# A change to a kernel

A Trainium2 kernel in raw Bass. Each change is traced through the code before it is run; then its result is given, and at the end why.

## The inputs

From the reference program:

~~~python
kernel_name = 'mk_conv_preact_d1_conv_nchw128_846b3b'
_drawn_inputs = setup_inputs
def setup_inputs(seed: int = 0):
    np.random.seed(seed)
    _w = jnp.asarray
    def _rec_inputs():
        import jax
        import jax.numpy as jnp
        _gk = jax.random.key(seed)
        x = -0.0001142 + 0.9999 * jax.random.normal(jax.random.fold_in(_gk, 1), (64, 128, 36, 100), jnp.float32)
        return x
    x = _rec_inputs()
    def _L0_conv_setup():
        import jax, jax.numpy as jnp
        import numpy as np
        B, C, H, W = (64, 128, 36, 100)
        KSZ = 9
        PAD = 4
        key = jax.random.key(seed)
        k1, k2 = jax.random.split(key, 2)
        x = jax.random.normal(k1, (B, C, H, W), dtype=jnp.float32)
        kernel = jax.random.normal(k2, (C, KSZ, 1, C), dtype=jnp.float32) * 0.02
        bias = jnp.zeros((C,), dtype=jnp.float32)
        return {'x': x, 'kernel': kernel, 'bias': bias}
    _L0_conv_all = _L0_conv_setup()
    _L0_conv_in = {k: v for k, v in _L0_conv_all.items() if k in ('kernel', 'bias', )}
    del _L0_conv_all
    return {
        "x": x,
        "L0_conv_kernel": _L0_conv_in["kernel"],
        "L0_conv_bias": _L0_conv_in["bias"],
    }
def setup_inputs(seed=0):
    import zlib
    import numpy as np
    out = dict(_drawn_inputs(seed))
    spreads = {'L0_conv_bias': (0.0, 0.1)}
    factors = {}
    for name, (base, spread) in spreads.items():
        noise = np.random.default_rng([zlib.crc32(name.encode()), seed]).standard_normal(out[name].shape)
        drawn = base * np.exp(spread * noise) if base else spread * noise
        out[name] = jnp.asarray(drawn.astype(out[name].dtype))
    for name, factor in factors.items():
        out[name] = (out[name] * factor).astype(out[name].dtype)
    return out
~~~

## The kernel

This version passes the check below.

~~~python
import concourse.bass as bass
from concourse import mybir
from contextlib import ExitStack
def conv_scan_kernel(nc: bass.Bass, x: bass.AP, taps: bass.AP, bias: bass.AP, out: bass.AP):
    f32 = mybir.dt.float32
    ALU = mybir.AluOpType
    ACT = mybir.ActivationFunctionType
    IMAGES, C, H, W = x.shape
    TAPS = taps.shape[1]
    PAD = TAPS // 2
    NORM_GROUP = 4
    EPS = 1e-5
    CHAINS = (0, 1)
    G = 8
    GROUPS = IMAGES // (len(CHAINS) * G)
    ROWS = GROUPS * H
    M = 3
    BLOCKS = TAPS // M
    STREAMS = 2 * M - 1
    U = W // M + 1
    K = U
    S = G * K
    PLANE = S + 2
    R = 3
    CHUNKS = H // R
    ALL_CHUNKS = GROUPS * CHUNKS
    XS, NS = 3, 2
    HALF = H // 2 * W
    PIECES = 4
    PIECE = HALF // PIECES
    SLOTS, FIRST_SLOTS = 4, 7
    BN = 2 * PIECES * 6
    AGGREGATE, MEANS, VARIANCES, SCALES = 29, 30, 31, 32
    LANES = (0, 1)
    LEAD = 2
    STEPS = ROWS + LEAD
    MIDDLE = G // 2
    HALVES = ((0, MIDDLE), (MIDDLE, G))
    def work(lane, step):
        if step < LEAD:
            return (0, step) + HALVES[lane]
        if step < ROWS:
            return (lane, step - LEAD * lane, 0, G)
        return (1, step - LEAD) + HALVES[lane]
    def step_of(c, n):
        return n + LEAD * c
    def sources(lane, step):
        c, n, lo, hi = work(lane, step)
        if n % H == 0:
            return []
        return [(s, max(lo, a), min(hi, b)) for s in LANES for sc, sn, a, b in [work(s, step - 1)]
                if sc == c and max(lo, a) < min(hi, b)]
    def readers(lane, step):
        return [r for r in LANES if step + 1 < STEPS and lane in [s for s, _, _ in sources(r, step + 1)]]
    def before_next_group(c, step):
        g, r = divmod(step - LEAD * c, H)
        return (g, r) if g + 1 < GROUPS else None
    readings = {step: [] for step in range(STEPS)}
    def read_from(c, g, first):
        step = first
        for j in range(2 * G):
            for squares in (False, True):
                while len(readings[step]) == (3 if step < H and step % R == 1 else 2):
                    step += 1
                readings[step].append((c, g, j, squares))
    read_from(0, 1, LEAD + 1)
    read_from(1, 1, LEAD + 1)
    for g in range(2, GROUPS):
        read_from(1, g, H * (g - 1) - 4)
        read_from(0, g, H * (g - 1) + AGGREGATE - 2 * G)
    def norm_part(c, k, at):
        if c == 0 and k == 1:
            return (0, G) if at == R - 1 else (0, 0)
        return ((0, 3), (3, 6), (6, 8))[at]
    x_view = x.rearrange("b c h w -> c b (h w)")
    out_view = out.rearrange("b c h w -> c b (h w)")
    def first_image(c, g):
        return (c * GROUPS + g) * G
    ctx = ExitStack()
    with ctx:
        def sb(name, shape, dt=f32):
            return ctx.enter_context(nc.sbuf_tensor(name, shape, dt))
        def sem(name):
            return ctx.enter_context(nc.semaphore(name))
        def per_chain(make, name):
            return [make(f"{name}{c}") for c in CHAINS]
        def per_lane(make, name):
            return [make(f"{name}{lane}") for lane in LANES]
        xr = per_chain(lambda n: sb(n, [C, XS, G, R * W]), "xr")
        xn = per_chain(lambda n: sb(n, [C, NS, R, M, S]), "xn")
        positive = per_lane(lambda n: sb(n, [C, G, W]), "positive")
        z = per_lane(lambda n: sb(n, [C, 7 * PLANE]), "z")
        e = per_lane(lambda n: sb(n, [C, M, S]), "e")
        middle = per_lane(lambda n: sb(n, [C, 2, S]), "middle")
        ends = per_lane(lambda n: sb(n, [C, 2, S]), "ends")
        plus_one = per_lane(lambda n: sb(n, [C, G, U]), "plus_one")
        part = per_lane(lambda n: sb(n, [C, 2, G, U]), "part")
        w = sb("w", [C, STREAMS, BLOCKS, C])
        bias_col = sb("bias_col", [C, 1])
        stat_in = sb("stat_in", [C, SLOTS, HALF])
        bn = sb("bn", [C, G, BN])
        mean_var = per_chain(lambda n: sb(n, [C, G, 2]), "mean_var")
        minus_base = per_chain(lambda n: sb(n, [C, G]), "minus_base")
        sums = per_chain(lambda n: sb(n, [C, 2, 2, G]), "sums")
        sum_work = per_chain(lambda n: sb(n, [C, 5, G]), "sum_work")
        unused = sb("unused", [C, 2, HALF], mybir.dt.bfloat16)
        stat = per_chain(lambda n: sb(n, [C, 6, G]), "stat")
        norm = per_chain(lambda n: sb(n, [C, 2, 2, G]), "norm")
        group_mean = sb("group_mean", [C, C])
        warm = sb("warm", [C, 1])
        def bank(name):
            return ctx.enter_context(nc.psum_tensor(name, [C, 512], f32))
        one_ps = bank("one_ps")
        minus_ps = bank("minus_ps")
        y_ps = per_lane(lambda n: ctx.enter_context(nc.psum_tensor(n, [C, M, 512], f32)), "y_ps")
        mean_ps, variance_ps = one_ps[:, 0:G], one_ps[:, G:2 * G]
        spare = xr[1][:, XS - 1, :, :].rearrange("p g n -> p (g n)")
        w_raw = spare[:, 0:TAPS * C].rearrange("p (t j o) -> p j t o", t=BLOCKS, j=M)
        w_work = spare[:, TAPS * C:TAPS * C + 2 * BLOCKS * C].rearrange("p (i t o) -> p i t o", i=2, t=BLOCKS)
        weights_loaded = sem("weights_loaded")
        x_loaded = [[sem(f"x_loaded{c}_{s}") for s in range(XS)] for c in CHAINS]
        x_stored = [[sem(f"x_stored{c}_{s}") for s in range(XS)] for c in CHAINS]
        stat_loaded = [sem(f"stat_loaded{s}") for s in range(FIRST_SLOTS)]
        stat_taken = [sem(f"stat_taken{s}") for s in range(FIRST_SLOTS)]
        sum_taken = sem("sum_taken")
        mask_cleared = sem("mask_cleared")
        mask_ready = sem("mask_ready")
        pads_cleared = sem("pads_cleared")
        rows_cleared = sem("rows_cleared")
        weights_step = sem("weights_step")
        planes_written = sem("planes_written")
        one_done = per_lane(sem, "one_done")
        one_taken = per_lane(sem, "one_taken")
        minus_done = per_lane(sem, "minus_done")
        ends_done = per_lane(sem, "ends_done")
        part_ready = per_lane(sem, "part_ready")
        y02_ready = per_lane(sem, "y02_ready")
        y1_ready = per_lane(sem, "y1_ready")
        q_ready = per_lane(sem, "q_ready")
        e_ready = per_lane(sem, "e_ready")
        f_ready = per_lane(sem, "f_ready")
        middle_ready = per_lane(sem, "middle_ready")
        e2_ready = per_lane(sem, "e2_ready")
        ends_ready = per_lane(sem, "ends_ready")
        plane0_read = per_lane(sem, "plane0_read")
        positive_ready = per_lane(sem, "positive_ready")
        row_final = per_lane(sem, "row_final")
        norm_ready = per_chain(sem, "norm_ready")
        first_normalised = sem("first_normalised")
        first_norm_ready = sem("first_norm_ready")
        base_taken = per_chain(sem, "base_taken")
        sums_step = per_chain(sem, "sums_step")
        stats_step = per_chain(sem, "stats_step")
        mean_in = per_chain(sem, "mean_in")
        mean_out = per_chain(sem, "mean_out")
        var_in = per_chain(sem, "var_in")
        var_out = per_chain(sem, "var_out")
        var_eps = per_chain(sem, "var_eps")
        root_ready = per_chain(sem, "root_ready")
        warmed = sem("warmed")
        block = ctx.enter_context(nc.Block())
        def x_row(c, n, lo, hi):
            k, r = divmod(n, R)
            return xr[c][:, k % XS, lo:hi, r * W:(r + 1) * W]
        def xn_row(c, n, lo, hi):
            k, r = divmod(n, R)
            return xn[c][:, k % NS, r, :, K * lo:K * hi]
        D = (PLANE, 2 * PLANE, 1, PLANE + 1, 2 * PLANE + 1)
        F2, F1 = 3 * PLANE, 4 * PLANE
        def plane(lane, at, lo, hi):
            return z[lane][:, at + K * lo:at + K * hi]
        def planes(lane, first, second, lo, hi):
            apart, at = second - first, first + K * lo
            return z[lane][:, at:at + 2 * apart].rearrange("p (i n) -> p i n", n=apart)[:, :, 0:K * (hi - lo)]
        def planes3(lane, lo, hi):
            return z[lane][:, 1:1 + M * PLANE].rearrange("p (m n) -> p m n", n=PLANE)[:, :, K * lo:K * hi]
        def by_image(a):
            return a.rearrange("p (g k) -> p g k", k=K)
        def image_planes(c, k, b):
            rows = xr[c][:, k % XS, b, :].rearrange("p (r w) -> p r w", w=W)
            at = K * b
            return ((rows[:, :, 0:W:M], xn[c][:, k % NS, :, 0, at:at + U]),
                    (rows[:, :, 1:W].rearrange("p r (k m) -> p r m k", m=M)[:, :, 0:2, :],
                     xn[c][:, k % NS, :, 1:M, at:at + U - 1]))
        FIRST_NORM = ((0, 2), (4, 6))
        FIRST_NORM_1 = (0, 4)
        half_slot, half_use = {}, {}
        uses = [0] * FIRST_SLOTS
        CHUNK_OF_SLOT = {SLOTS: (0, 1), SLOTS + 1: (0, 2), SLOTS + 2: (1, 1)}
        def half_in(slot):
            if slot < SLOTS:
                return stat_in[:, slot, :]
            c, k = CHUNK_OF_SLOT[slot]
            return xr[c][:, k, :, :].rearrange("p g n -> p (g n)")[:, 0:HALF]
        def place_half(c, g, j, slot):
            half_slot[c, g, j] = slot
            half_use[c, g, j] = uses[slot]
            uses[slot] += 1
        FIRST_ORDER = list(range(2 * G - 4)) + [2 * G - 4, 2 * G - 2, 2 * G - 3, 2 * G - 1]
        for c in CHAINS:
            for i, j in enumerate(FIRST_ORDER):
                place_half(c, 0, j, (2 * G * c + i) % FIRST_SLOTS)
        first_uses = list(uses)
        for c in CHAINS:
            for g in range(1, GROUPS):
                for j in range(2 * G):
                    place_half(c, g, j, 2 * c + j % 2)
        def summed(c, g):
            return range(G) if g else range(0, G, 2)
        def summed_before(c, g):
            return sum(len(summed(c, i)) for i in range(g))
        STAT_STEPS = 8
        SUM_STEPS = 3
        WEIGHT_STEPS = 6
        @block.sync
        def _(sp):
            def load_half(c, g, j):
                slot, use = half_slot[c, g, j], half_use[c, g, j]
                b, half = divmod(j, 2)
                if use:
                    sp.wait_ge(stat_taken[slot], use)
                sp.dma_start(
                    half_in(slot),
                    x_view[:, first_image(c, g) + b, half * HALF:(half + 1) * HALF],
                ).then_inc(stat_loaded[slot], 16)
            def load(c, k):
                g, part = divmod(k, CHUNKS)
                if k >= XS:
                    sp.wait_ge(x_stored[c][k % XS], 16 * (k // XS))
                sp.dma_start(
                    xr[c][:, k % XS, :, :],
                    x_view[:, first_image(c, g):first_image(c, g) + G, part * R * W:(part + 1) * R * W],
                ).then_inc(x_loaded[c][k % XS], 16)
            def store(c, k):
                g, part = divmod(k, CHUNKS)
                last = {}
                for n in range(R * k, R * (k + 1)):
                    for lane in LANES:
                        if work(lane, step_of(c, n))[0] == c:
                            last[lane] = step_of(c, n)
                for lane in last:
                    sp.wait_ge(row_final[lane], last[lane] + 1)
                sp.dma_start(
                    out_view[:, first_image(c, g):first_image(c, g) + G, part * R * W:(part + 1) * R * W],
                    xr[c][:, k % XS, :, :],
                ).then_inc(x_stored[c][k % XS], 16)
            for j in range(FIRST_SLOTS):
                load_half(0, 0, j)
            sp.dma_start(spare[:, 0:TAPS * C], taps.rearrange("c k one o -> c (k one o)")).then_inc(weights_loaded, 16)
            sp.dma_start(bias_col[:, :], bias.rearrange("(c one) -> c one", one=1)).then_inc(weights_loaded, 16)
            for c in CHAINS:
                for j in FIRST_ORDER[FIRST_SLOTS if c == 0 else 0:-4]:
                    load_half(c, 0, j)
                load(c, 0)
                for j in FIRST_ORDER[-4:]:
                    load_half(c, 0, j)
            for slot in range(SLOTS, FIRST_SLOTS):
                c, k = CHUNK_OF_SLOT[slot]
                sp.wait_ge(stat_taken[slot], first_uses[slot])
                load(c, k)
                if slot == SLOTS:
                    for j in range(2):
                        load_half(0, 1, j)
            sp.wait_ge(weights_step, WEIGHT_STEPS)
            load(1, XS - 1)
            for j in range(2):
                load_half(1, 1, j)
            for step in range(STEPS):
                for c, g, j, squares in readings[step]:
                    if squares and j + 2 < 2 * G:
                        load_half(c, g, j + 2)
                for c in CHAINS:
                    at = before_next_group(c, step)
                    if at and at[1] == AGGREGATE and at[0] + 2 < GROUPS:
                        for j in range(2):
                            load_half(c, at[0] + 2, j)
                for c in CHAINS:
                    k, part = divmod(step - LEAD * c, R)
                    if part == 0 and 0 < k <= ALL_CHUNKS:
                        store(c, k - 1)
                    if part == R - 2 and 0 < k <= ALL_CHUNKS - XS:
                        load(c, k - 1 + XS)
            g, part = divmod(ALL_CHUNKS - 1, CHUNKS)
            for r in range(R):
                step = step_of(1, R * (ALL_CHUNKS - 1) + r)
                for lane in LANES:
                    if work(lane, step)[0] == 1:
                        sp.wait_ge(row_final[lane], step + 1)
                first = (part * R + r) * W
                sp.dma_start(
                    out_view[:, first_image(1, g):first_image(1, g) + G, first:first + W],
                    x_row(1, R * (ALL_CHUNKS - 1) + r, 0, G),
                ).then_inc(x_stored[1][(ALL_CHUNKS - 1) % XS], 16)
            for c in CHAINS:
                for s in range(XS):
                    count = len(range(s, ALL_CHUNKS, XS))
                    if c == 1 and s == (ALL_CHUNKS - 1) % XS:
                        count += R - 1
                    sp.wait_ge(x_stored[c][s], 16 * count)
        @block.gpsimd
        def _(pool):
            nc.gpsimd.memset(group_mean[:, :], 1.0 / NORM_GROUP).then_inc(mask_cleared, 1)
            blocks = group_mean[:, :].rearrange("p (a b) -> p a b", b=NORM_GROUP)
            pool.wait_ge(mask_cleared, 1)
            nc.gpsimd.affine_select(out=blocks, in_=blocks, compare_op=ALU.is_ge, fill=0.0, base=0,
                                    pattern=[[-NORM_GROUP, C // NORM_GROUP], [0, NORM_GROUP]],
                                    channel_multiplier=1).then_inc(mask_cleared, 1)
            pool.wait_ge(mask_cleared, 2)
            nc.gpsimd.affine_select(out=blocks, in_=blocks, compare_op=ALU.is_ge, fill=0.0,
                                    base=NORM_GROUP - 1,
                                    pattern=[[NORM_GROUP, C // NORM_GROUP], [0, NORM_GROUP]],
                                    channel_multiplier=-1).then_inc(mask_ready, 1)
            for c in CHAINS:
                nc.gpsimd.memset(xn[c][:, :, :, :, :], 0.0).then_inc(rows_cleared, 1)
            def final(lane, step):
                c, n, lo, hi = work(lane, step)
                pool.wait_ge(positive_ready[lane], step + 1)
                if step + 1 < STEPS:
                    pool.wait_ge(ends_ready[1] if lane else middle_ready[1], step + 2)
                nc.gpsimd.tensor_tensor(x_row(c, n, lo, hi), positive[lane][:, lo:hi, :], x_row(c, n, lo, hi),
                                        ALU.add).then_inc(row_final[lane], 1)
            for step in range(STEPS):
                for lane in LANES:
                    final(lane, step)
        @block.tensor
        def _(pe):
            def products(bank, weight, moving, start=False, stop=False):
                return nc.tensor.matmul(bank, weight, moving, start=start, stop=stop,
                                        skip_group_check=True)
            def blocks_of(bank, i, stream, images, first, end, onto=False):
                for t in (1, 0, 2):
                    lo, hi = max(first, 1 - t), min(end, U + 1 - t)
                    last = products(by_image(bank[:, 0:S])[:, images, lo - first:hi - first], w[:, i, t, :],
                                    by_image(stream)[:, images, lo + t - 1:hi + t - 1],
                                    not onto and t == 1, t == BLOCKS - 1)
                return last
            def middle_products(lane, step):
                _, _, lo, hi = work(lane, step)
                other, other_step = 1 - lane, step if lane else step - 1
                pe.wait_ge(e_ready[lane], step + 1)
                if step:
                    pe.wait_ge(plane0_read[lane], step)
                blocks_of(y_ps[lane][:, 0, :], 3, e[lane][:, 1, :], slice(lo, hi), 0, U)
                pe.wait_ge(middle_ready[lane], step + 1)
                if other_step >= 0:
                    pe.wait_ge(one_taken[other], other_step + 1)
                blocks_of(one_ps, 1, middle[lane][:, 0, :], slice(lo, hi), 0, U).then_inc(one_done[lane], 1)
                if other_step >= 0:
                    pe.wait_ge(part_ready[other], 2 * other_step + 2)
                blocks_of(minus_ps, 2, middle[lane][:, 1, :], slice(lo, hi), 0, U).then_inc(minus_done[lane], 1)
            def end_products(lane, step):
                _, _, lo, hi = work(lane, step)
                pe.wait_ge(y02_ready[lane], step + 1)
                pe.wait_ge(ends_ready[lane], step + 1)
                blocks_of(y_ps[lane][:, 2, :], 0, ends[lane][:, 0, :], slice(lo, hi), 1, U, onto=True)
                blocks_of(y_ps[lane][:, 1, :], 4, ends[lane][:, 1, :], slice(lo, hi), 0, U - 1,
                          onto=True).then_inc(ends_done[lane], 1)
            def average_means(c, g):
                pe.wait_ge(mean_in[c], g + 1)
                nc.tensor.matmul(mean_ps, group_mean[:, :], mean_var[c][:, :, 0],
                                 start=True, stop=True).then_inc(mean_out[c], 1)
            def average_variances(c, g):
                pe.wait_ge(var_in[c], g + 1)
                nc.tensor.matmul(variance_ps, group_mean[:, :], stat[c][:, 1, :],
                                 start=True, stop=True).then_inc(var_out[c], 1)
            def averages(step):
                for c in CHAINS:
                    at = before_next_group(c, step)
                    if at and at[1] in (MEANS, VARIANCES):
                        pe.wait_ge(one_taken[1], step + 1)
                        if at[1] == MEANS:
                            average_means(c, at[0] + 1)
                        else:
                            average_variances(c, at[0] + 1)
            def averages_read(step):
                for c in CHAINS:
                    at = before_next_group(c, step)
                    if at and at[1] == MEANS:
                        pe.wait_ge(var_in[c], at[0] + 2)
                    if at and at[1] == VARIANCES:
                        pe.wait_ge(var_eps[c], at[0] + 2)
            def stay_warm(count):
                for _ in range(count):
                    products(one_ps[:, 0:512], w[:, 0, 0, :], w[:, 0:2, 0:2, :], start=True, stop=True)
            pe.wait_ge(pads_cleared, 1)
            for lane in LANES:
                for j in range(1, M):
                    last = products(y_ps[lane][:, j, :], z[lane][:, 0:C], z[lane][:, 0:512], start=True, stop=True)
            last.then_inc(planes_written, 1)
            pe.wait_ge(mask_ready, 1)
            pe.wait_ge(weights_step, WEIGHT_STEPS)
            average_means(0, 0)
            average_variances(0, 0)
            pe.wait_ge(var_eps[0], 1)
            stay_warm(3)
            def first_averages_1():
                pe.wait_ge(one_taken[1], LEAD)
                average_means(1, 0)
                average_variances(1, 0)
                pe.wait_ge(var_eps[1], 1)
            for step in range(STEPS):
                if step == LEAD:
                    first_averages_1()
                middle_products(0, step)
                middle_products(1, step)
                averages(step)
                for lane in LANES:
                    end_products(lane, step)
                averages_read(step)
        @block.scalar
        def _(act):
            def normalise(c, k, first, end):
                g = k // CHUNKS
                if first == 0 and (c or k):
                    act.wait_ge(x_loaded[c][k % XS], 16 * (k // XS + 1))
                    act.wait_ge(stats_step[c], STAT_STEPS * (g + 1))
                    if k >= NS:
                        for lane in LANES:
                            act.wait_ge(q_ready[lane], step_of(c, R * (k - NS + 1) - 1) + 1)
                for b in range(first, end):
                    for rows, rows_n in image_planes(c, k, b):
                        last = nc.scalar.activation(rows_n, rows, ACT.Identity,
                                                    scale=norm[c][:, g % 2, 0, b:b + 1],
                                                    bias=norm[c][:, g % 2, 1, b:b + 1])
                if end == G:
                    last.then_inc(norm_ready[c], 1)
                return last
            def take_one(lane, step):
                _, _, lo, hi = work(lane, step)
                act.wait_ge(one_done[lane], step + 1)
                if step:
                    act.wait_ge(part_ready[lane], 2 * step)
                nc.scalar.activation(plus_one[lane][:, lo:hi, :], by_image(one_ps[:, 0:S])[:, lo:hi, 0:U],
                                     ACT.Identity, bias=bias_col[:, 0:1]).then_inc(one_taken[lane], 1)
            def positive_part(lane, step):
                _, _, lo, hi = work(lane, step)
                for reader in readers(lane, step):
                    act.wait_ge(q_ready[reader], step + 2)
                if not readers(lane, step):
                    act.wait_ge(ends_done[lane], step + 1)
                    act.wait_ge(y1_ready[lane], step + 1)
                if step:
                    act.wait_ge(row_final[lane], step)
                nc.scalar.activation(positive[lane][:, lo:hi, 0:W:M],
                                     by_image(y_ps[lane][:, 0, 0:S])[:, lo:hi, 0:U],
                                     ACT.Relu).then_inc(plane0_read[lane], 1)
                nc.scalar.activation(
                    positive[lane][:, lo:hi, 1:W].rearrange("p g (k m) -> p m g k", m=M)[:, 0:2, :, :],
                    y_ps[lane][:, 1:M, 0:S].rearrange("p m (g k) -> p m g k", k=K)[:, :, lo:hi, 0:U - 1],
                    ACT.Relu).then_inc(positive_ready[lane], 1)
            taken = []
            def take_sum(c, g, j):
                b, half = divmod(j, 2)
                slot, use = half_slot[c, g, j], half_use[c, g, j]
                if g and j == 0:
                    act.wait_ge(mean_in[c], g)
                act.wait_ge(stat_loaded[slot], 16 * (use + 1))
                if half == 0:
                    nc.scalar.activation(minus_base[c][:, b:b + 1], half_in(slot)[:, 0:1], ACT.Copy,
                                         scale=-1.0).then_inc(base_taken[c], 1)
                    act.wait_ge(base_taken[c], summed_before(c, g) + summed(c, g).index(b) + 1)
                if taken:
                    act.wait_ge(sum_taken, len(taken))
                nc.scalar.activation(unused[:, 0, :], half_in(slot), ACT.Identity,
                                     bias=minus_base[c][:, b:b + 1],
                                     accum_out=sums[c][:, 0, half, b:b + 1]).then_inc(sum_taken, 1)
            def take_square_sum(c, g, j):
                b, half = divmod(j, 2)
                slot, use = half_slot[c, g, j], half_use[c, g, j]
                if taken:
                    act.wait_ge(stat_taken[taken[-1][0]], taken[-1][1] + 1)
                nc.scalar.activation(unused[:, 1, :], half_in(slot), ACT.Square,
                                     bias=minus_base[c][:, b:b + 1],
                                     accum_out=sums[c][:, 1, half, b:b + 1]).then_inc(stat_taken[slot], 1)
                taken.append((slot, use))
            def roots(c, g):
                act.wait_ge(var_eps[c], g + 1)
                nc.scalar.activation(stat[c][:, 3, :], stat[c][:, 2, :], ACT.Sqrt).then_inc(root_ready[c], 1)
            def read(c, g, j, squares):
                if squares:
                    take_square_sum(c, g, j)
                else:
                    take_sum(c, g, j)
            def normalised_in(step):
                early, mid, late = [], [], []
                for c in CHAINS:
                    k, at = divmod(step - LEAD * c, R)
                    if not 0 <= k < ALL_CHUNKS - 1:
                        continue
                    first, end = norm_part(c, k + 1, at)
                    if step >= ROWS:
                        mid.append((c, k + 1, first, end))
                    elif c == 0:
                        early.append((c, k + 1, first, min(first + 1, end)))
                        mid.append((c, k + 1, first + 1, end))
                    else:
                        split = first + (at == R - 1)
                        mid.append((c, k + 1, first, split))
                        late.append((c, k + 1, split, end))
                return [[part for part in parts if part[2] < part[3]] for parts in (early, mid, late)]
            def take_half(c, j):
                take_sum(c, 0, j)
                take_square_sum(c, 0, j)
            act.wait_ge(warmed, 1)
            nc.scalar.activation(warm[:, 0:1], warm[:, 0:1], ACT.Sqrt)
            halves_1 = [2 * b + half for b in summed(1, 0) for half in range(2)]
            for b in summed(0, 0):
                for half in range(2):
                    take_half(0, 2 * b + half)
            take_half(1, halves_1[0])
            roots(0, 0)
            act.wait_ge(rows_cleared, len(CHAINS))
            act.wait_ge(x_loaded[0][0], 16)
            act.wait_ge(stats_step[0], STAT_STEPS)
            for first, end in FIRST_NORM:
                normalise(0, 0, first, end).then_inc(first_norm_ready, 1)
            act.wait_ge(weights_loaded, 32)
            take_half(1, halves_1[1])
            take_half(1, halves_1[2])
            take_one(0, 0)
            take_one(1, 0)
            take_half(1, halves_1[3])
            take_half(1, halves_1[4])
            positive_part(0, 0)
            positive_part(1, 0)
            take_half(1, halves_1[5])
            take_one(0, 1)
            take_one(1, 1)
            take_half(1, halves_1[6])
            take_half(1, halves_1[7])
            positive_part(0, 1)
            positive_part(1, 1)
            roots(1, 0)
            normalise(1, 0, *FIRST_NORM_1).then_inc(first_norm_ready, 1)
            for step in range(LEAD, STEPS):
                early, mid, late = normalised_in(step)
                take_one(0, step)
                for c in CHAINS:
                    at = before_next_group(c, step)
                    if at and at[1] == SCALES:
                        roots(c, at[0] + 1)
                for reading in readings[step][:1]:
                    read(*reading)
                for part in early:
                    normalise(*part)
                take_one(1, step)
                for reading in readings[step][1:2]:
                    read(*reading)
                for part in mid:
                    normalise(*part)
                positive_part(0, step)
                for part in late:
                    normalise(*part)
                for reading in readings[step][2:]:
                    read(*reading)
                positive_part(1, step)
        @block.vector
        def _(dve):
            def clear(a):
                return nc.vector.memset(a, 0.0)
            clear(warm[:, :]).then_inc(warmed, 1)
            for lane in LANES:
                clear(z[lane][:, :])
                last = clear(y_ps[lane][:, 0, :])
            last.then_inc(pads_cleared, 1)
            def take_pieces(c, j, first=0, end=PIECES):
                b, half = divmod(j, 2)
                slot, use = half_slot[c, 0, j], half_use[c, 0, j]
                if first == 0:
                    dve.wait_ge(stat_loaded[slot], 16 * (use + 1))
                for at in range(first, end):
                    i = 6 * (half * PIECES + at)
                    last = nc.vector.bn_stats(bn[:, b, i:i + 6],
                                              half_in(slot)[:, at * PIECE:(at + 1) * PIECE])
                if end == PIECES:
                    last.then_inc(stat_taken[slot], 1)
            def channel_stats(c, g, end=True):
                images, count = summed(c, g), H * W
                of = slice(images.start, images.stop, images.step)
                base = SUM_STEPS * g
                total, mean, square = sum_work[c][:, 0:2, of], sum_work[c][:, 2, of], sum_work[c][:, 3, of]
                last = 2 * images[-1] + 1
                dve.wait_ge(stat_taken[half_slot[c, g, last]], half_use[c, g, last] + 1)
                nc.vector.tensor_tensor(total, sums[c][:, :, 0, of], sums[c][:, :, 1, of],
                                        ALU.add).then_inc(sums_step[c], 1)
                dve.wait_ge(sums_step[c], base + 1)
                nc.vector.tensor_scalar(mean, total[:, 0, :], 1.0 / count, None, ALU.mult).then_inc(sums_step[c], 1)
                dve.wait_ge(sums_step[c], base + 2)
                nc.vector.tensor_tensor(square, mean, mean, ALU.mult).then_inc(sums_step[c], 1)
                nc.vector.tensor_tensor(mean_var[c][:, of, 0], mean, minus_base[c][:, of], ALU.subtract)
                dve.wait_ge(sums_step[c], base + 3)
                last = nc.vector.scalar_tensor_tensor(mean_var[c][:, of, 1], total[:, 1, :], 1.0 / count, square,
                                                      ALU.mult, ALU.subtract)
                if end:
                    last.then_inc(mean_in[c], 1)
            def group_variance(c, g):
                base = STAT_STEPS * g
                dve.wait_ge(mean_out[c], g + 1)
                nc.vector.tensor_tensor(stat[c][:, 4, :], mean_var[c][:, :, 0], mean_ps,
                                        ALU.subtract).then_inc(stats_step[c], 1)
                nc.vector.tensor_scalar(stat[c][:, 0, :], mean_ps, -1.0, None, ALU.mult)
                dve.wait_ge(stats_step[c], base + 1)
                nc.vector.tensor_tensor(stat[c][:, 5, :], stat[c][:, 4, :], stat[c][:, 4, :],
                                        ALU.mult).then_inc(stats_step[c], 1)
                dve.wait_ge(stats_step[c], base + 2)
                nc.vector.tensor_tensor(stat[c][:, 1, :], stat[c][:, 5, :], mean_var[c][:, :, 1],
                                        ALU.add).then_inc(var_in[c], 1)
            def variance_eps(c, g):
                dve.wait_ge(var_out[c], g + 1)
                nc.vector.tensor_scalar(stat[c][:, 2, :], variance_ps, EPS, None,
                                        ALU.add).then_inc(var_eps[c], 1)
            def scale_and_shift(c, g):
                base = STAT_STEPS * g
                scale, shift = norm[c][:, g % 2, 0, :], norm[c][:, g % 2, 1, :]
                dve.wait_ge(root_ready[c], g + 1)
                nc.vector.reciprocal(stat[c][:, 4, :], stat[c][:, 3, :]).then_inc(stats_step[c], 1)
                dve.wait_ge(stats_step[c], base + 3)
                nc.vector.tensor_tensor(stat[c][:, 5, :], stat[c][:, 4, :], stat[c][:, 4, :],
                                        ALU.mult).then_inc(stats_step[c], 1)
                dve.wait_ge(stats_step[c], base + 4)
                nc.vector.tensor_tensor(stat[c][:, 3, :], stat[c][:, 5, :], stat[c][:, 2, :],
                                        ALU.mult).then_inc(stats_step[c], 1)
                dve.wait_ge(stats_step[c], base + 5)
                nc.vector.tensor_scalar(stat[c][:, 5, :], stat[c][:, 3, :], -0.5, 1.5, ALU.mult,
                                        ALU.add).then_inc(stats_step[c], 1)
                dve.wait_ge(stats_step[c], base + 6)
                nc.vector.tensor_tensor(scale, stat[c][:, 4, :], stat[c][:, 5, :],
                                        ALU.mult).then_inc(stats_step[c], 1)
                dve.wait_ge(stats_step[c], base + 7)
                nc.vector.tensor_tensor(shift, stat[c][:, 0, :], scale, ALU.mult).then_inc(stats_step[c], 1)
            def outer_outputs(lane, step):
                _, _, lo, hi = work(lane, step)
                one, minus = plus_one[lane][:, lo:hi, :], by_image(minus_ps[:, 0:S])[:, lo:hi, 0:U]
                t1, t2 = part[lane][:, 0, lo:hi, :], part[lane][:, 1, lo:hi, :]
                two, y_1, y_2 = (by_image(y_ps[lane][:, j, 0:S])[:, lo:hi, :] for j in range(M))
                dve.wait_ge(one_taken[lane], step + 1)
                dve.wait_ge(minus_done[lane], step + 1)
                if step:
                    dve.wait_ge(y1_ready[lane], step)
                nc.vector.tensor_tensor(t1, one, minus, ALU.add).then_inc(part_ready[lane], 1)
                nc.vector.tensor_tensor(t2, one, minus, ALU.subtract).then_inc(part_ready[lane], 1)
                dve.wait_ge(part_ready[lane], 2 * step + 1)
                if step:
                    dve.wait_ge(positive_ready[lane], step)
                nc.vector.scalar_tensor_tensor(y_1[:, :, 0:U - 1], two[:, :, 0:U - 1], 4.0, t1[:, :, 0:U - 1],
                                               ALU.mult, ALU.add)
                nc.vector.tensor_tensor(y_2[:, :, 0:U - 1], t1[:, :, 1:U], two[:, :, 1:U],
                                        ALU.add).then_inc(y02_ready[lane], 1)
            def inner_outputs(lane, step):
                _, _, lo, hi = work(lane, step)
                two = by_image(y_ps[lane][:, 0, 0:S])[:, lo:hi, 0:U]
                dve.wait_ge(part_ready[lane], 2 * step + 2)
                dve.wait_ge(y02_ready[lane], step + 1)
                nc.vector.scalar_tensor_tensor(two, two, 2.0, part[lane][:, 1, lo:hi, :], ALU.mult,
                                               ALU.add).then_inc(y1_ready[lane], 1)
            def input_row(lane, step):
                c, n, lo, hi = work(lane, step)
                if n >= R:
                    dve.wait_ge(norm_ready[c], n // R)
                if step:
                    dve.wait_ge(ends_ready[lane], step)
                if n % H == 0:
                    last = nc.vector.tensor_copy(planes3(lane, lo, hi), xn_row(c, n, lo, hi))
                for source, a, b in sources(lane, step):
                    dve.wait_ge(ends_done[source], step)
                    dve.wait_ge(y1_ready[source], step)
                    last = nc.vector.scalar_tensor_tensor(planes3(lane, a, b), y_ps[source][:, :, K * a:K * b], 0.0,
                                                          xn_row(c, n, a, b), ALU.max, ALU.add)
                last.then_inc(q_ready[lane], 1)
            def first_streams(lane, step):
                _, _, lo, hi = work(lane, step)
                at = slice(K * lo, K * hi)
                shape = [C, 2, K * (hi - lo)]
                dve.wait_ge(q_ready[lane], step + 1)
                nc.vector.tensor_tensor(e[lane][:, 0:2, at], planes(lane, D[0], D[1], lo, hi),
                                        planes(lane, D[2], D[3], lo, hi), ALU.subtract).then_inc(e_ready[lane], 1)
                nc.vector.tensor_tensor(planes(lane, F2, F1, lo, hi),
                                        plane(lane, D[2], lo, hi)[:, None, :].to_broadcast(shape),
                                        planes(lane, D[3], D[1], lo, hi), ALU.subtract).then_inc(f_ready[lane], 1)
            def last_streams(lane, step):
                _, _, lo, hi = work(lane, step)
                at = slice(K * lo, K * hi)
                shape = [C, 2, K * (hi - lo)]
                dve.wait_ge(f_ready[lane], step + 1)
                nc.vector.scalar_tensor_tensor(middle[lane][:, :, at], planes(lane, D[1], F1, lo, hi), 2.0,
                                               plane(lane, F2, lo, hi)[:, None, :].to_broadcast(shape),
                                               ALU.mult, ALU.add).then_inc(middle_ready[lane], 1)
            def last_difference(lane, step):
                _, _, lo, hi = work(lane, step)
                nc.vector.tensor_tensor(e[lane][:, 2, K * lo:K * hi], plane(lane, D[2], lo, hi),
                                        plane(lane, D[4], lo, hi), ALU.subtract).then_inc(e2_ready[lane], 1)
            def end_streams(lane, step):
                _, _, lo, hi = work(lane, step)
                at = slice(K * lo, K * hi)
                dve.wait_ge(e2_ready[lane], step + 1)
                nc.vector.scalar_tensor_tensor(ends[lane][:, :, at], e[lane][:, 0:2, at], 2.0, e[lane][:, 1:3, at],
                                               ALU.mult, ALU.subtract).then_inc(ends_ready[lane], 1)
            def small_statistics(c, step):
                at = before_next_group(c, step)
                if at and at[1] == AGGREGATE:
                    channel_stats(c, at[0] + 1)
                if at and at[1] == MEANS:
                    group_variance(c, at[0] + 1)
                if at and at[1] == VARIANCES:
                    variance_eps(c, at[0] + 1)
                if at and at[1] == SCALES:
                    scale_and_shift(c, at[0] + 1)
            def make_weights():
                a0, a1, a2 = (w_raw[:, j, :, :] for j in range(M))
                outer, mixed = w_work[:, 0, :, :], w_work[:, 1, :, :]
                dve.wait_ge(weights_loaded, 32)
                nc.vector.tensor_tensor(outer, a0, a2, ALU.add).then_inc(weights_step, 1)
                nc.vector.scalar_tensor_tensor(mixed, a2, 4.0, a0, ALU.mult, ALU.add).then_inc(weights_step, 1)
                nc.vector.tensor_scalar(w[:, 0, :, :], a0, 0.5, None, ALU.mult)
                nc.vector.tensor_copy(w[:, 4, :, :], a2)
                dve.wait_ge(weights_step, 2)
                nc.vector.tensor_tensor(w[:, 1, :, :], outer, a1, ALU.add).then_inc(weights_step, 1)
                nc.vector.tensor_tensor(w[:, 2, :, :], outer, a1, ALU.subtract).then_inc(weights_step, 1)
                nc.vector.scalar_tensor_tensor(w[:, 3, :, :], a1, 2.0, mixed, ALU.mult,
                                               ALU.add).then_inc(weights_step, 1)
                dve.wait_ge(weights_step, 5)
                nc.vector.tensor_scalar(w[:, 1, :, :], w[:, 1, :, :], 0.5, None, ALU.mult)
                nc.vector.tensor_scalar(w[:, 2, :, :], w[:, 2, :, :], 1.0 / 6.0, None, ALU.mult)
                nc.vector.tensor_scalar(w[:, 3, :, :], w[:, 3, :, :], -1.0 / 6.0, None,
                                        ALU.mult).then_inc(weights_step, 1)
            def put_together(c, images):
                dve.drain()
                for image in images:
                    last = nc.vector.bn_aggr(mean_var[c][:, image, :], bn[:, image, :])
                return last
            def normalise_first(c, images):
                for b in images:
                    for rows, rows_n in image_planes(c, 0, b):
                        last = nc.vector.tensor_scalar(rows_n, rows, norm[c][:, 0, 0, b:b + 1],
                                                       norm[c][:, 0, 1, b:b + 1], ALU.mult, ALU.add)
                last.then_inc(first_normalised, 1)
            def row_begins(lane, step):
                input_row(lane, step)
                first_streams(lane, step)
                last_streams(lane, step)
            def row_ends(step):
                outer_outputs(0, step)
                inner_outputs(0, step)
                last_difference(0, step)
                last_difference(1, step)
                end_streams(0, step)
                end_streams(1, step)
                outer_outputs(1, step)
                inner_outputs(1, step)
                for c in CHAINS:
                    small_statistics(c, step)
            pieced = [[b for b in range(G) if b not in summed(c, 0)] for c in CHAINS]
            for b in pieced[0]:
                take_pieces(0, 2 * b)
                if b == pieced[0][-1]:
                    put_together(0, pieced[0][:-1])
                take_pieces(0, 2 * b + 1)
                if b == pieced[0][0]:
                    make_weights()
            channel_stats(0, 0, end=False)
            put_together(0, pieced[0][-1:]).then_inc(mean_in[0], 1)
            halves_1 = [2 * b + half for b in pieced[1] for half in range(2)]
            group_variance(0, 0)
            variance_eps(0, 0)
            take_pieces(1, halves_1[0], 0, 2)
            scale_and_shift(0, 0)
            dve.wait_ge(rows_cleared, len(CHAINS))
            dve.wait_ge(x_loaded[0][0], 16)
            dve.wait_ge(stats_step[0], STAT_STEPS)
            for lane in LANES:
                normalise_first(0, range(FIRST_NORM[lane][1], HALVES[lane][1]))
            dve.wait_ge(planes_written, 1)
            for lane in LANES:
                dve.wait_ge(first_normalised, lane + 1)
                dve.wait_ge(first_norm_ready, lane + 1)
                row_begins(lane, 0)
            take_pieces(1, halves_1[0], 2, PIECES)
            take_pieces(1, halves_1[1])
            row_ends(0)
            for lane in LANES:
                row_begins(lane, 1)
            for j in halves_1[2:4]:
                take_pieces(1, j)
            row_ends(1)
            for j in halves_1[4:7]:
                take_pieces(1, j)
            put_together(1, pieced[1][:-1])
            take_pieces(1, halves_1[7])
            channel_stats(1, 0, end=False)
            put_together(1, pieced[1][-1:]).then_inc(mean_in[1], 1)
            input_row(0, LEAD)
            group_variance(1, 0)
            first_streams(0, LEAD)
            variance_eps(1, 0)
            last_streams(0, LEAD)
            scale_and_shift(1, 0)
            dve.wait_ge(x_loaded[1][0], 16)
            dve.wait_ge(stats_step[1], STAT_STEPS)
            normalise_first(1, range(FIRST_NORM_1[1], G))
            dve.wait_ge(first_normalised, len(LANES) + 1)
            dve.wait_ge(first_norm_ready, len(LANES) + 1)
            row_begins(1, LEAD)
            for step in range(LEAD, STEPS):
                row_ends(step)
                if step + 1 < STEPS:
                    for lane in LANES:
                        row_begins(lane, step + 1)
def kernel(x, L0_conv_kernel, L0_conv_bias):
    import numpy as np
    import concourse.bacc as bacc
    from concourse import mybir
    from concourse.bass_utils import run_bass_kernel_spmd
    nc = bacc.Bacc("TRN2", target_bir_lowering=False, num_devices=1)
    arrays, args = {}, []
    for name, a in (("x", x), ("taps", L0_conv_kernel), ("bias", L0_conv_bias)):
        a = np.ascontiguousarray(a)
        arrays[f"in_{name}"] = a
        args.append(nc.dram_tensor(f"in_{name}", a.shape, mybir.dt.from_np(a.dtype), kind="ExternalInput").ap())
    out = nc.dram_tensor("out", arrays["in_x"].shape, mybir.dt.float32, kind="ExternalOutput").ap()
    conv_scan_kernel(nc, *args, out)
    r = run_bass_kernel_spmd(nc, [arrays], core_ids=[0])
    return r.results[0]["out"]
~~~

## The check

Each version is built for the chip and then run in the instruction-level simulator with its race detector on. The run must end, and the outputs must be finite and agree with the reference within bounds. A version can fail by a data race, a semaphore race, a deadlock, NaN or inf, wrong values, a read of memory that it has not written, or a refusal by the build. The simulator fills memory that was never written with NaN and refuses most reads of bytes that still belong to an earlier tile. The race detector takes semaphore waits and drains, with what follows from them, as order. Queue order serves between TensorE's matmuls and transposes, except in the row-tile case below; on another engine it does not order a compute instruction's write after an earlier compute instruction's read, whatever the distance. It also counts as data races, when nothing orders them, two engines on one PSUM bank and 32-partition quadrant, reads included; two matmuls from different row tiles of one tiling mode into one bank and quadrant; and two Pool instructions in which different Q7 cores both read or both write the same 16 partitions, the cores being counted from each operand's start partition. A wait on an engine's compute instruction covers its earlier compute instructions. Most reads of SBUF or PSUM bytes last written under another tensor's name are refused, padding included.

## Change 1, to the kernel above

~~~diff
--- before.py
+++ after.py
@@ -316,7 +316,7 @@
                 c, n, lo, hi = work(lane, step)
                 pool.wait_ge(positive_ready[lane], step + 1)
                 if step + 1 < STEPS:
-                    pool.wait_ge(ends_ready[1] if lane else middle_ready[1], step + 2)
+                    pool.wait_ge(y1_ready[0] if lane else ends_ready[1], step + 2)
                 nc.gpsimd.tensor_tensor(x_row(c, n, lo, hi), positive[lane][:, lo:hi, :], x_row(c, n, lo, hi),
                                         ALU.add).then_inc(row_final[lane], 1)
             for step in range(STEPS):
@@ -693,6 +693,8 @@
                 _, _, lo, hi = work(lane, step)
                 at = slice(K * lo, K * hi)
                 dve.wait_ge(e2_ready[lane], step + 1)
+                if step:
+                    dve.wait_ge(ends_done[lane], step)
                 nc.vector.scalar_tensor_tensor(ends[lane][:, :, at], e[lane][:, 0:2, at], 2.0, e[lane][:, 1:3, at],
                                                ALU.mult, ALU.subtract).then_inc(ends_ready[lane], 1)
             def small_statistics(c, step):
@@ -737,16 +739,13 @@
             def row_begins(lane, step):
                 input_row(lane, step)
                 first_streams(lane, step)
+                last_difference(lane, step)
                 last_streams(lane, step)
+                end_streams(lane, step)
             def row_ends(step):
-                outer_outputs(0, step)
-                inner_outputs(0, step)
-                last_difference(0, step)
-                last_difference(1, step)
-                end_streams(0, step)
-                end_streams(1, step)
-                outer_outputs(1, step)
-                inner_outputs(1, step)
+                for lane in LANES:
+                    outer_outputs(lane, step)
+                    inner_outputs(lane, step)
                 for c in CHAINS:
                     small_statistics(c, step)
             pieced = [[b for b in range(G) if b not in summed(c, 0)] for c in CHAINS]
@@ -792,7 +791,9 @@
             group_variance(1, 0)
             first_streams(0, LEAD)
             variance_eps(1, 0)
+            last_difference(0, LEAD)
             last_streams(0, LEAD)
+            end_streams(0, LEAD)
             scale_and_shift(1, 0)
             dve.wait_ge(x_loaded[1][0], 16)
             dve.wait_ge(stats_step[1], STAT_STEPS)
~~~

### Trace

1. Hunks in order.
 - Pool `final`: the lane 0 wait moves from `middle_ready[1]` to `ends_ready[1]`, and the lane 1 wait from `ends_ready[1]` to `y1_ready[0]`. The threshold stays `step + 2`.
 - `end_streams`: adds a wait on `ends_done[lane]` for `step`, in front of the write of `ends[lane]`.
 - `row_begins` / `row_ends`: `last_difference` (writes `e[lane][:, 2]`, increments `e2_ready`) and `end_streams` (writes `ends`, increments `ends_ready`) move into `row_begins`. `row_ends` keeps outer and inner outputs, lane 0 then lane 1, then statistics.
 - Step `LEAD` of lane 0, written out by hand: the same two calls are added around `last_streams(0, LEAD)`.

2. Counts. Does each lane still issue each moved call once per step? Steps 0 and 1 use `row_begins` for both lanes. Step 2 lane 0 is the hand-written sequence, and lane 1 is `row_begins(1, LEAD)`. The loop then does `row_ends(step)` and `row_begins(lane, step + 1)` up to STEPS-1 = 145 (GROUPS 4, ROWS 144, STEPS 146). So `e2_ready` and `ends_ready` reach `step + 1` in step order, with DVE as sole incrementer. `ends_done` is incremented only by PE, once per lane and step. No semaphore gains a second producer.

3. Read after write inside a row. `last_difference` reads z planes D[2] and D[4], written by `input_row`. `first_streams`, just ahead, has `dve.wait_ge(q_ready[lane], step + 1)`. `end_streams` reads `e[lane][:, 0:2]` and `e[lane][:, 1:3]`: its `e2_ready` wait covers `last_difference` and, as an earlier DVE instruction, the write in `first_streams`. `last_streams` still waits for `f_ready`. Image ranges come from the same `work(lane, step)`: at step 0 lanes hold images 0–3 and 4–7, at step 2 all eight, so nothing unwritten is read.

4. DVE writes after earlier DVE reads. Queue order does not serve here, so each needs a wait. At step s, `input_row` waits `ends_ready[lane]` for s, signalled by `end_streams(lane, s-1)`. That call is now last in `row_begins(lane, s-1)`, hence after every read of z, F1, F2 and e by that lane's row. This closes z (rewritten by `input_row`), F2/F1 and `e[:, 0:2]` (by `first_streams`) and `e[:, 2]` (by `last_difference`).

5. PE reads against DVE rewrites. Is `e[:, 1]` still being read by `middle_products(lane, s-1)` when `first_streams(lane, s)` rewrites it, particularly at a group start such as step 36 lane 0, where `sources` is empty? `outer_outputs(lane, s-1)` ran before on DVE with `dve.wait_ge(minus_done[lane], step + 1)`, and that increment sits on the last matmul of `middle_products`, after the e read. The same wait covers `middle`. For `ends`, a group start has no `ends_done` wait in `input_row`; the added `dve.wait_ge(ends_done[lane], step)` supplies it. At step 36 it asks for 36, which `end_products(0, 35)` gives. With split rows (step 145 reads both lanes) the wait on the own lane also suffices. Step 0 has no earlier reader.

6. PSUM after `ends_ready` moves ahead of the outputs. Formerly `ends_ready[0]` implied `inner_outputs(0)` was finished; now it does not. Does `end_products(0, s)` meet DVE in a bank? It waits `y02_ready[lane]` for s+1, whose increment is on the y_2 write and covers the y_1 write before it. PE then writes banks 2 and 1 of `y_ps[0]` while `inner_outputs(0)` touches only bank 0. The PSUM rule of the Trainium skill is per bank and quadrant, so these are apart.
 Who used `ends_done` as proof of inner output? `input_row` also waits `y1_ready[source]`, and `positive_part` waits either `q_ready` of the reader or both `ends_done` and `y1_ready`. `middle_products(0, s+1)` overwrites bank 0 only after `plane0_read`, which follows that ACT read. Closed.

7. `input_row` reads `y_ps[source]` and a later `outer_outputs` rewrites banks 1 and 2, both on DVE. The `q_ready` wait in the reader's `first_streams` orders this for either lane, before `row_ends`. ACT's reads are covered by `positive_ready[lane]` for step. `minus_ps` passes between lanes by `part_ready`, unchanged: `middle_products(1, s)` asks `part_ready[0]` for 2s+2, and DVE gives it in `outer_outputs(0, s)` ahead of `outer_outputs(1, s)`.

8. Deadlock through the new DVE wait. At step 1, `end_streams(0, 1)` asks `ends_done[0]` for 1. `end_products(0, 0)` needs `y02_ready[0]` from `row_ends(0)` and `ends_ready[0]` from `row_begins(0, 0)`, both earlier on DVE; PE first passes `middle_products(1, 0)`, which needs `one_taken[0]` and `part_ready[0]` of step 0, also earlier. At step 2, PE reaches `first_averages_1` only after the end products of step 1, so `ends_done[0]` at 2 is met; `var_in[1]` and `var_eps[1]` are issued on DVE without needing PE step 2's middle products. In a middle step with averages, e.g. step 30, `averages` needs `one_taken[1]` at 31 and `mean_in` from row 29's statistics; `averages_read` comes after the end products. No cycle.

9. Deadlock through Pool. `final(0, s)` asks `ends_ready[1]` for s+2, given in `row_begins(1, s+1)`. That needs PE's end products of step s and `norm_ready` from ACT up to step s; ACT on the way runs `positive_part(0, s)`, which asks `row_final[0]` only for s, i.e. `final(0, s-1)`. `final(1, s)` asks `y1_ready[0]` for s+2, from `inner_outputs(0, s+1)`. That needs `take_one(0, s+1)`, behind `positive_part(1, s)` on ACT, which asks `row_final[1]` for s, i.e. `final(1, s-1)`. DVE needs `positive_ready[0]` for s+1, which also asks only earlier finals. At s = 144 the target is 146, reached in `row_ends(145)`; s = 145 has no such wait.

10. Does SP close a cycle? At step 5, `store(1, 0)` asks `row_final[1]` for 5, so `y1_ready[0]` at 6, from `row_ends(5)`. ACT's `take_one(0, 5)` precedes ACT's step 5 readings. A half read by step 4 was requested when SP handled the reading two halves earlier, at step 3 or before, or ahead of the loop. The next x chunk goes out at part 1, several steps before its normalisation finishes. The former lane 1 wait also ended in `row_ends` of the same step, so SP is held no later there; lane 0 is held to the end of `row_begins(1, 5)`, which needs nothing SP has yet to issue.

11. Memory order carried by the replaced Pool waits: `final` reads `positive` and rewrites an xr row. `positive_ready` covers ACT's write and, being later on ACT, its normalising reads of that row; DVE's early reads follow through `q_ready`. Neither old wait was the only guard. No operand form is new, so legality and space do not change; arithmetic is identical.

12. Forecast: no race, missing count or cycle was found. The riskiest access is the earlier write of `ends[lane]` at a group start while PE may still read the previous row's streams; `dve.wait_ge(ends_done[lane], step)` closes it. The version is expected to pass.

Verdict before the run: it passes the check (chance of passing: 94 in 100).

### Result

The version passed the check. It also gave the right result on a Trainium2 chip.

## Why change 1 passed

A near version failed with a data race:

~~~text
RaceCondition: Single-core race (core 0)
WRITE(ends0) without proper synchronization with prior op READ(ends0) which is PE instruction #1084, but this WRITE is only synchronized with PE instructions through #1083.
Prior Instruction I-3186 :  PE Matmult wait:S[ends_ready0]>=36 out=[dt.float32@y_ps0_set+1024:[[1536, 128], [34, 8], [1, 33]]] in=[dt.float32@ends0_set+1:[[544, 128], [34, 8], [1, 33]], dt.float32@w_set+128:[[1920, 128], [1, 128]]] start_tensor_calc=False stop_tensor_calc=False tile_size=(128, 128) tile_position=(0, 0) 
[cut]
~~~

From that version to this one:

~~~diff
--- before.py
+++ after.py
@@ -694,4 +694,6 @@
                 at = slice(K * lo, K * hi)
                 dve.wait_ge(e2_ready[lane], step + 1)
+                if step:
+                    dve.wait_ge(ends_done[lane], step)
                 nc.vector.scalar_tensor_tensor(ends[lane][:, :, at], e[lane][:, 0:2, at], 2.0, e[lane][:, 1:3, at],
                                                ALU.mult, ALU.subtract).then_inc(ends_ready[lane], 1)
~~~

The place most likely to break is the write of `ends[lane]`, which now sits in `row_begins`, while PE may still read the previous row's streams in `end_products`. On ordinary rows `input_row` already waits `ends_done[source]`. At a group start (`n % H == 0`) `sources` returns an empty list, so that wait is absent. `minus_done` in `outer_outputs` covers only `middle_products`, which PE issues before `end_products`. The line that holds it is `dve.wait_ge(ends_done[lane], step)` in `end_streams`.

The near version lacks exactly that line. Its message names a WRITE of `ends0` against a PE matmul READ of `ends0` that waited `ends_ready0` >= 36, so `end_products(0, 35)`. The output of 33 columns for each of 8 images at offset 1024, bank 2 of `y_ps[0]`, and the input offset 1 fit the first `blocks_of` of that call. The unordered write is then likely `end_streams(0, 36)`, lane 0's first row of the second group. With the wait for 36 restored, the increment on that call's last matmul orders it.

In the passing kernel before the change, `end_streams` stood in `row_ends`, behind `outer_outputs(0, step)`. That waits `minus_done[0]` for the new row, and PE issues those middle products after the old row's end products.

The trace in hindsight. The forecast was right, and step 5 decided it: it named step 36 of lane 0, the empty `sources`, and the wait for 36 that `end_products(0, 35)` meets; the near run bears this out. 
Step 7 holds at group starts too: at step 36 lane 0 has no source read, while lane 1 at step 36 is row 34 and reads lane 1; there is then nothing to order for lane 0. Step 5's aside "step 145 reads both lanes" is wrong if it means that one lane's row reads both: by `sources`, each lane at step 145 reads only its own, both lanes at step 144 read lane 1, and lane 0 at step 2 reads both. Its conclusion does not rest on this, since the last reader of `ends[lane]` is always `end_products` of the same lane. 
Step 10 is the loosest, arguing SP's progress in words for one store; the passing run settles the doubts of steps 8 to 10 about deadlock for the simulator, and the chip run also ended correctly.

To carry over. When a buffer's rewrite moves ahead of instructions that waited on the consuming engine, check the iterations where a conditional wait drops out, here a group's first row, for a remaining wait on the last reader.
